# A change to a kernel

A Trainium2 kernel in raw Bass. Each change is traced through the code before it is run; then its result is given, and at the end why.

## The kernel

This version passes the check below.

~~~python
from contextlib import ExitStack
import concourse.bass as bass
from concourse import mybir
P = 128
QUAD = 32
WHOLE = 12
PE_TAKES = {"whole": 1.31, "group": 0.45, "fill": 0.92, "tiles": 0.33, "layer1": 2.6, "layer2": 1.75, "layer3": 0.45}
HANDS_TAKE = {"whole": 1.9, "group": 0.5, "fill": 0.35, "tiles": 0.55, "layer1": 0.6, "layer2": 0.4, "layer3": 0.3}
PACKING = 2.3
HAND_OVER = 0.25
PACK_LATER = 4
LAYERS = ("tiles", "layer1", "layer2", "layer3")
FINAL_MARGIN = 2.5
GATHER = 1.038
FIRST_LANDING = 4.8
FIRST_TABLE, PREPARED = 6.5, 11.2
def landing(count):
    return max(FIRST_LANDING + GATHER * count, 11.0 + 0.83 * count)
def plan_steps(ahead, n_whole, groups, n_chunks, n_fills):
    streams = [
        [("group", n) for n in range(len(groups))],
        [("fill", (c, f)) for c in range(n_chunks) for f in range(n_fills)],
        [(step, n_chunks - 1) for step in LAYERS],
        [(step, c) for c in range(n_chunks - 1) for step in LAYERS],
        [("whole", (k, h)) for k in range(n_whole) for h in range(2)],
    ]
    gathers = [sum(end - first for _, first, end in groups[:n + 1]) for n in range(len(groups))]
    never = float("inf")
    now, hands = 0.0, PREPARED
    done = {}
    prepared = {(k, h): FIRST_TABLE + (PREPARED - FIRST_TABLE) * k / (ahead - 1) for k in range(ahead) for h in range(2)}
    plan, banks, half_done, to_pack = [], [], False, None
    def ready(step, x):
        if step == "group":
            return never if half_done else landing(gathers[x])
        if step == "whole":
            return prepared[x]
        bank_free = done[banks[-2]] if step in ("fill", "tiles") and len(banks) > 1 else 0.0
        if step == "fill":
            needed = [("group", n) for n, (c, _, _) in enumerate(groups) if c == x[0]]
            if x[0] > 0:
                needed.append(("whole", (n_whole - 1, 1)))
        elif step == "tiles":
            needed = [("pack", x)] + [("layer1", x - 1)] * (x > 0)
        else:
            n = LAYERS.index(step)
            needed = [(LAYERS[n - 1], x)] + [(after, x - 1) for after in LAYERS[n + 1:n + 2] if x > 0]
        return max([bank_free] + [done.get(s, never) for s in needed])
    final = landing(gathers[-1]) + FINAL_MARGIN
    def start(stream):
        step, x = stream[0]
        at = max(now, ready(step, x))
        if step in ("layer1", "layer2") and x < n_chunks - 1 and streams[1] and at + PE_TAKES[step] > final:
            return never
        return at
    while any(streams):
        best = min((stream for stream in streams if stream), key=start)
        step, x = best.pop(0)
        now = max(now, ready(step, x)) + PE_TAKES[step]
        if step == "whole":
            half_done = x[1] == 0
            done[step, x] = now + HAND_OVER + HANDS_TAKE["group"]
            if x[0] + ahead < n_whole:
                hands += HANDS_TAKE[step]
                prepared[x[0] + ahead, x[1]] = hands + HAND_OVER
        else:
            free = now if step == "group" else max(now, hands)
            done[step, x] = free + HANDS_TAKE[step] + 2 * HAND_OVER
            if step != "group":
                hands = free + HANDS_TAKE[step] + HAND_OVER
        if step in ("fill", "tiles"):
            banks.append((step, x))
        plan.append((step, x, round(now, 1)))
        if step == "fill" and x[1] == n_fills - 1:
            to_pack = (x[0], len(plan) + PACK_LATER * (x[0] == 0))
        if to_pack and len(plan) >= to_pack[1]:
            c = to_pack[0]
            plan.append(("pack", c, round(hands, 1)))
            hands = max(hands, done["fill", (c, n_fills - 1)]) + PACKING
            done["pack", c] = hands + HAND_OVER
            to_pack = None
    return [(step, x) for step, x, _ in plan], plan
def slot_order(row_counts):
    small = sorted(range(len(row_counts)), key=lambda f: (row_counts[f], f))[:WHOLE]
    return sorted(small) + [f for f in range(len(row_counts)) if f not in small]
def pair_places(n_slots, at):
    places = []
    for j in range(1, n_slots, 2):
        places.append((j, at, j + 1))
        at += 2 * (j + 1)
    return places, at
def dlrm_tower_kernel(nc, dense, ids, ids_whole, tables, w1, b1, w2, b2, w3, out):
    F32, F32R, I32 = mybir.dt.float32, mybir.dt.float32r, mybir.dt.int32
    ALU, ACT = mybir.AluOpType, mybir.ActivationFunctionType
    NF = len(tables)
    NG = NF - WHOLE
    B, NDENSE = dense.shape
    H1, H2 = w2.shape
    CHUNKS = B // P
    T1, T2 = H1 // P, H2 // P
    SQ = P // QUAD
    NQ = P // SQ
    TG = 4
    GROUPS = [(c, first, min(first + TG, NF)) for c in range(CHUNKS)
              for first in range(WHOLE if c else 0, NF, TG)]
    B1 = B - P
    ROWBUFS = 2
    TABLEBUFS = 5
    PARTBUFS = 3
    AHEAD = PARTBUFS - 1
    FILLG = 8
    FILLS = NQ // FILLG
    TROWS = tables[0].shape[0]
    BLOCKS = -(-TROWS // P)
    TP = TROWS // BLOCKS
    assert all(t.shape[0] == TROWS for t in tables[:WHOLE]) and TP * BLOCKS == TROWS
    PLACES, NPACKED = pair_places(NF, NDENSE)
    KT = -(-NPACKED // P)
    KSIZE = [min(P, NPACKED - k * P) for k in range(KT)]
    HALF = T1 // 2
    assert HALF == T2 == 2 and NF <= QUAD and NF % 2 == 1
    ACT_BLOCKS = 2
    DVE_BLOCKS = BLOCKS - ACT_BLOCKS
    HALVES = [list(range(h * DVE_BLOCKS // 2, (h + 1) * DVE_BLOCKS // 2)) + [DVE_BLOCKS + h] for h in range(2)]
    assert ACT_BLOCKS == 2 and DVE_BLOCKS % 2 == 0
    plan = plan_steps(AHEAD, WHOLE, GROUPS, CHUNKS, FILLS)[0]
    turns = [(step, x[0] if step == "whole" else x) for step, x in plan
             if step == "group" or step == "whole" and x[1] == 1]
    def groups_of(c):
        return [n for n in range(len(GROUPS)) if GROUPS[n][0] == c]
    turn_at = {t: n for n, t in enumerate(turns)}
    fills = [(step, x) for step, x in plan if step in ("fill", "tiles")]
    fill_at = {t: n for n, t in enumerate(fills)}
    with ExitStack() as ctx:
        def sb(name, shape, dt=F32):
            return ctx.enter_context(nc.sbuf_tensor(name, shape, dt))
        def psum(name, shape):
            return ctx.enter_context(nc.psum_tensor(name, shape, F32))
        def sem(name):
            return ctx.enter_context(nc.semaphore(name))
        ids_sb = sb("ids_sb", [P, NF + (CHUNKS - 1) * NG], I32)
        ident = sb("ident", [P, P])
        rows = sb("rows", [P, ROWBUFS, NF, P])
        rows_t = sb("rows_t", [P, CHUNKS, P, NF])
        ids_wide = sb("ids_wide", [TP, TABLEBUFS, B1], I32)
        row_no = sb("row_no", [TP, BLOCKS])
        minus_row_no = sb("minus_row_no", [TP, BLOCKS])
        distance = sb("distance", [TP, ACT_BLOCKS, B1])
        table_sb = sb("table_sb", [TP, TABLEBUFS, BLOCKS * P])
        table_hi = sb("table_hi", [TP, PARTBUFS, BLOCKS * P], F32R)
        table_lo = sb("table_lo", [TP, PARTBUFS, BLOCKS * P], F32R)
        onehot = sb("onehot", [TP, PARTBUFS, BLOCKS, B1], F32R)
        prods = sb("prods", [P, NF, NQ])
        packed = sb("packed", [P, CHUNKS, NPACKED])
        packed_t = sb("packed_t", [P, KT, P])
        w1_sb = sb("w1_sb", [P, KT, H1])
        w2_sb = sb("w2_sb", [P, T1, H2])
        w3_sb = sb("w3_sb", [P, T2])
        b1_sb = sb("b1_sb", [P, T1])
        b2_sb = sb("b2_sb", [P, T2])
        h1_sb = sb("h1_sb", [P, T1, P])
        h2_sb = sb("h2_sb", [P, T2, P])
        y_sb = sb("y_sb", [1, B])
        turned_ps = [psum(f"turned_ps{i}", [P, TG, P]) for i in range(2)]
        ids_ps = [psum(f"ids_ps{i}", [P, B]) for i in range(2)]
        SPLIT_J = 11
        DVE_PLACES = [x for x in PLACES if x[0] < SPLIT_J]
        ACT_PLACES = [x for x in PLACES if x[0] >= SPLIT_J]
        prod_ps = [psum(f"prod_ps{i}", [P, 4, P]) for i in range(2)]
        mlp_ps = [psum("mlp_ps_dve", [P, 4, P]), psum("mlp_ps_act", [P, 4, P])]
        row_ps = ids_ps[0][0:TP, 0:BLOCKS]
        def flip_ps(c, i):
            return mlp_ps[i][:].rearrange("p a b -> p (a b)") if c == 0 else ids_ps[i][:]
        def mlp_bank(c, i):
            return turned_ps[i] if c == CHUNKS - 1 else mlp_ps[i]
        def h1_ps(c, t):
            return mlp_bank(c, t // HALF)[:, t % HALF, :]
        def h2_ps(c, u):
            return mlp_bank(c, u)[:, HALF, :]
        def y_ps(c):
            return mlp_bank(c, 0)[0:1, HALF + 1, :]
        ids_in = sem("ids_in")
        ids_wide_in = [sem(f"ids_wide_in{k}") for k in range(WHOLE)]
        table_in = [sem(f"table_in{k}") for k in range(WHOLE)]
        layer_in = sem("layer_in")
        ident_zero = sem("ident_zero")
        ident_ready = sem("ident_ready")
        row_no_ready = sem("row_no_ready")
        minus_row_no_ready = sem("minus_row_no_ready")
        pads_ready = sem("pads_ready")
        gathered = [sem(f"gathered_c{c}_s{first}") for c, first, _ in GROUPS]
        rows_placed = sem("rows_placed")
        hi_made = sem("hi_made")
        lo_made = sem("lo_made")
        distance_made = sem("distance_made")
        dve_onehot = sem("dve_onehot")
        act_onehot = sem("act_onehot")
        product_done = sem("product_done")
        turned = sem("turned")
        act_turned = sem("act_turned")
        dve_turned = sem("dve_turned")
        filled = sem("filled")
        dve_fill = sem("dve_fill")
        act_fill = sem("act_fill")
        flipped = sem("flipped")
        dve_packed = sem("dve_packed")
        act_packed = sem("act_packed")
        tiles_copied = sem("tiles_copied")
        layer1 = sem("layer1")
        dve_h1 = sem("dve_h1")
        act_h1 = sem("act_h1")
        layer2 = sem("layer2")
        dve_h2 = sem("dve_h2")
        act_h2 = sem("act_h2")
        layer3 = sem("layer3")
        y_copied = sem("y_copied")
        y_out = sem("y_out")
        LAYER_IN = 16 * 6
        def wait(eng, semaphore, value):
            if value > 0:
                eng.wait_ge(semaphore, value)
        def bank(step, x):
            return prod_ps[fill_at[step, x] % 2]
        def fill_bank(x):
            return bank("fill", x)[:].rearrange("p a b -> p (a b)")[:, 0:FILLG * QUAD].rearrange(
                "p (m j) -> p m j", j=QUAD)
        def dve_turns(n):
            return n > turn_at["whole", WHOLE - 1] and n % 2 == 1
        def wait_turns(eng, n):
            by_dve = sum(dve_turns(i) for i in range(n + 1))
            eng.wait_ge(act_turned, n + 1 - by_dve)
            wait(eng, dve_turned, by_dve)
        def copy_group(copy, n):
            c, first, end = GROUPS[n]
            return copy(rows_t[:, c, :, first:end],
                        turned_ps[turn_at["group", n] % 2][:, 0:end - first, :].rearrange("d f b -> d b f"))
        def bank_free(eng, step, x):
            n = fill_at[step, x] - 2
            if n >= 0:
                before, y = fills[n]
                if before == "tiles":
                    eng.wait_ge(tiles_copied, y + 1)
                else:
                    eng.wait_ge((dve_fill, act_fill)[y[1] % 2], FILLS // 2 * y[0] + y[1] // 2 + 1)
        block = ctx.enter_context(nc.Block())
        @block.sync
        def _(sp):
            sp.dma_start(ids_sb[:], ids).then_inc(ids_in, 16)
            for k in range(WHOLE):
                if k >= TABLEBUFS:
                    sp.wait_ge(lo_made, k - TABLEBUFS + 1)
                    sp.wait_ge(dve_onehot, 2 * (k - TABLEBUFS + 1))
                    sp.wait_ge(distance_made, ACT_BLOCKS * (k - TABLEBUFS + 1))
                sp.dma_start(ids_wide[:, k % TABLEBUFS, :],
                             ids_whole[k:k + 1, :].to_broadcast([TP, B1])).then_inc(ids_wide_in[k], 16)
                sp.dma_start(table_sb[:, k % TABLEBUFS, :],
                             tables[k].rearrange("(p b) d -> p (b d)", b=BLOCKS)).then_inc(table_in[k], 16)
                if k == 7:
                    sp.dma_start(w1_sb[:], w1.rearrange("(k p) n -> p k n", p=P)).then_inc(layer_in, 16)
                    sp.dma_start(w2_sb[:], w2.rearrange("(t p) n -> p t n", p=P)).then_inc(layer_in, 16)
                    sp.dma_start(w3_sb[:], w3).then_inc(layer_in, 16)
                    sp.dma_start(b1_sb[:], b1).then_inc(layer_in, 16)
                    sp.dma_start(b2_sb[:], b2).then_inc(layer_in, 16)
                    sp.dma_start(packed[:, :, 0:NDENSE],
                                 dense.rearrange("(c p) k -> p c k", p=P)).then_inc(layer_in, 16)
            sp.wait_ge(y_copied, CHUNKS)
            sp.dma_start(out.rearrange("(a b) o -> a (b o)", a=1), y_sb[:]).then_inc(y_out, 16)
            sp.wait_ge(y_out, 16)
        @block.gpsimd
        def _(pool):
            nc.gpsimd.iota(row_no[:], pattern=[[1, BLOCKS]], base=0, channel_multiplier=BLOCKS,
                           allow_small_or_imprecise_dtypes=True).then_inc(row_no_ready, 1)
            nc.gpsimd.memset(ident[:], 0.0).then_inc(ident_zero, 1)
            pool.wait_ge(ident_zero, 1)
            nc.gpsimd.affine_select(out=ident[:], in_=ident[:], compare_op=ALU.not_equal, fill=1.0, base=0,
                                    pattern=[[-1, P]], channel_multiplier=1).then_inc(ident_ready, 1)
            pool.wait_ge(ids_in, 16)
            column = 0
            for n, (c, first, end) in enumerate(GROUPS):
                if c >= ROWBUFS:
                    pool.wait_ge(turned, 1 + max(m for m, (c1, first1, _) in enumerate(GROUPS)
                                                 if c1 == c - ROWBUFS and first1 < end))
                for slot in range(first, end):
                    nc.gpsimd.indirect_dma_start(
                        out=rows[:, c % ROWBUFS, slot, :], out_offset=None, in_=tables[slot][:, :],
                        in_offset=bass.IndirectOffsetOnAxis(ap=ids_sb[:, column:column + 1], axis=0)
                    ).then_inc(gathered[n], 16)
                    column += 1
        @block.tensor
        def _(pe):
            def turn_bank(n):
                if n >= 2:
                    wait_turns(pe, n - 2)
                return turned_ps[n % 2]
            def whole(x):
                k, h = x
                ps = turn_bank(turn_at["whole", k])
                for part, made in ((table_hi, hi_made), (table_lo, lo_made)):
                    pe.wait_ge(made, k + 1)
                    for b in HALVES[h]:
                        if part is table_hi:
                            if b < DVE_BLOCKS:
                                pe.wait_ge(dve_onehot, 2 * k + h + 1)
                            else:
                                pe.wait_ge(act_onehot, k + 1)
                        last = nc.tensor.matmul(
                            ps[:].rearrange("d a b -> d (a b)")[:, 0:B1],
                            part[:, k % PARTBUFS, b * P:(b + 1) * P], onehot[:, k % PARTBUFS, b, :],
                            start=(b == HALVES[0][0] and part is table_hi),
                            stop=(b == HALVES[1][-1] and part is table_lo))
                last.then_inc(product_done, 1)
            def group(n):
                c, first, end = GROUPS[n]
                ps = turn_bank(turn_at["group", n])
                pe.wait_ge(gathered[n], 16 * (end - first))
                for slot in range(first, end):
                    last = nc.tensor.transpose(ps[:, slot - first, :], rows[:, c % ROWBUFS, slot, :], ident[:])
                last.then_inc(turned, 1)
            def fill(x):
                c, f = x
                if f == 0:
                    needed = [turn_at["group", n] for n in groups_of(c)]
                    if c > 0:
                        needed.append(turn_at["whole", WHOLE - 1])
                    wait_turns(pe, max(needed))
                bank_free(pe, "fill", x)
                for k in range(FILLG):
                    m = FILLG * f + k
                    for s in range(SQ):
                        sample = rows_t[:, c, SQ * m + s, :]
                        last = nc.tensor.matmul(fill_bank(x)[QUAD * s:QUAD * s + NF - 1, k, 1:NF],
                                                sample[:, 0:NF - 1], sample[:, 1:NF], start=True, stop=True)
                last.then_inc(filled, 1)
            def tiles(c):
                bank_free(pe, "tiles", c)
                pe.wait_ge(dve_packed, c + 1)
                pe.wait_ge(act_packed, c + 1)
                if c == 0:
                    pe.wait_ge(layer_in, LAYER_IN)
                for k in range(KT):
                    last = nc.tensor.transpose(bank("tiles", c)[0:KSIZE[k], k, :],
                                               packed[:, c, k * P:k * P + KSIZE[k]], ident[:])
                last.then_inc(filled, 1)
            def layer1_(c):
                if c < CHUNKS - 1:
                    wait(pe, act_h2, c)
                    wait(pe, y_copied, c)
                else:
                    wait_turns(pe, len(turns) - 1)
                pe.wait_ge(tiles_copied, c + 1)
                for t in range(T1):
                    for k in range(KT):
                        last = nc.tensor.matmul(h1_ps(c, t), w1_sb[0:KSIZE[k], k, t * P:(t + 1) * P],
                                                packed_t[0:KSIZE[k], k, :], start=(k == 0), stop=(k == KT - 1))
                    if t % HALF == HALF - 1:
                        last.then_inc(layer1, 1)
            def layer2_(c):
                pe.wait_ge(dve_h1, HALF * (c + 1))
                for u in range(T2):
                    for t in range(T1):
                        if u == 0 and t >= HALF:
                            pe.wait_ge(act_h1, HALF * c + t - HALF + 1)
                        last = nc.tensor.matmul(h2_ps(c, u), w2_sb[:, t, u * P:(u + 1) * P], h1_sb[:, t, :],
                                                start=(t == 0), stop=(t == T1 - 1))
                    last.then_inc(layer2, 1)
            def layer3_(c):
                pe.wait_ge(dve_h2, c + 1)
                pe.wait_ge(act_h2, c + 1)
                for u in range(T2):
                    last = nc.tensor.matmul(y_ps(c), w3_sb[:, u:u + 1], h2_sb[:, u, :],
                                            start=(u == 0), stop=(u == T2 - 1))
                last.then_inc(layer3, 1)
            pe.wait_ge(ident_ready, 1)
            pe.wait_ge(pads_ready, 2)
            steps = {"whole": whole, "group": group, "fill": fill, "tiles": tiles,
                     "layer1": layer1_, "layer2": layer2_, "layer3": layer3_}
            for step, x in plan:
                if step in steps:
                    steps[step](x)
        def copy_fill(copy, x):
            samples = slice(x[1] * FILLG, (x[1] + 1) * FILLG)
            return copy(prods[:, 1:NF, samples].rearrange("p j m -> p m j"), fill_bank(x)[:, :, 1:NF])
        def copy_pairs(copy, c, i, j, at, width):
            first = QUAD * (j - (1, SPLIT_J)[i])
            return copy(packed[:, c, at:at + 2 * width].rearrange("p (a i) -> p a i", a=2),
                        flip_ps(c, i)[:, first:first + 2 * QUAD].rearrange("p (j i) -> p j i", i=QUAD)[:, :, 0:width])
        @block.vector
        def _(dve):
            def fill(x):
                c, f = x
                if f == 0:
                    wait(dve, flipped, 2 * c)
                if f % 2 == 0:
                    dve.wait_ge(filled, fill_at["fill", x] + 1)
                    copy_fill(nc.vector.tensor_copy, x).then_inc(dve_fill, 1)
            def group(n):
                if dve_turns(turn_at["group", n]):
                    dve.wait_ge(turned, n + 1)
                    copy_group(nc.vector.tensor_copy, n).then_inc(dve_turned, 1)
            def flip(c, i, first, end):
                at = QUAD * (first - (1, SPLIT_J)[i])
                nc.vector.transpose(flip_ps(c, i)[:, at:at + QUAD * (end - first)],
                                    prods[:, first:end, :].rearrange("p j m -> p (j m)")).then_inc(flipped, 1)
            def pack(c):
                dve.wait_ge(dve_fill, FILLS // 2 * (c + 1))
                dve.wait_ge(act_fill, FILLS // 2 * (c + 1))
                if c == 1:
                    dve.wait_ge(dve_onehot, 2 * WHOLE)
                elif c > 1:
                    dve.wait_ge(act_packed, c)
                    dve.wait_ge(dve_packed, c)
                flip(c, 1, SPLIT_J, NF)
                flip(c, 0, 1, SPLIT_J)
                dve.wait_ge(flipped, 2 * c + 2)
                for place in DVE_PLACES:
                    last = copy_pairs(nc.vector.tensor_copy, c, 0, *place)
                last.then_inc(dve_packed, 1)
            def layer1_(c):
                wait(dve, layer2, 2 * c)
                dve.wait_ge(layer1, 2 * c + 1)
                for t in range(HALF):
                    nc.vector.tensor_scalar(h1_sb[:, t, :], h1_ps(c, t), b1_sb[:, t:t + 1], 0.0,
                                            ALU.add, ALU.max).then_inc(dve_h1, 1)
            def layer2_(c):
                wait(dve, layer3, c)
                dve.wait_ge(layer2, T2 * c + 1)
                nc.vector.tensor_scalar(h2_sb[:, 0, :], h2_ps(c, 0), b2_sb[:, 0:1], 0.0,
                                        ALU.add, ALU.max).then_inc(dve_h2, 1)
            def layer3_(c):
                dve.wait_ge(layer3, c + 1)
                nc.vector.tensor_copy(y_sb[:, c * P:(c + 1) * P], y_ps(c)).then_inc(y_copied, 1)
            for ps in prod_ps:
                nc.vector.memset(ps[:], 0.0).then_inc(pads_ready, 1)
            dve.wait_ge(row_no_ready, 1)
            nc.vector.tensor_copy(row_ps, row_no[:]).then_inc(rows_placed, 1)
            dve.wait_ge(rows_placed, 1)
            def rest(k):
                dve.wait_ge(hi_made, k + 1)
                dve.wait_ge(table_in[k], 16)
                wait(dve, product_done, 2 * (k - PARTBUFS + 1))
                nc.vector.tensor_tensor(table_lo[:, k % PARTBUFS, :], table_sb[:, k % TABLEBUFS, :],
                                        table_hi[:, k % PARTBUFS, :].bitcast(F32), ALU.subtract).then_inc(lo_made, 1)
            def onehots(k, h):
                dve.wait_ge(ids_wide_in[k], 16)
                blocks = HALVES[h][:-1]
                shape = [TP, len(blocks), B1]
                nc.vector.tensor_tensor(
                    onehot[:, k % PARTBUFS, blocks[0]:blocks[-1] + 1, :],
                    ids_wide[:, k % TABLEBUFS, :].unsqueeze(1).to_broadcast(shape),
                    row_ps[:, blocks[0]:blocks[-1] + 1].unsqueeze(2).to_broadcast(shape),
                    ALU.is_equal).then_inc(dve_onehot, 1)
            def whole(x):
                k, h = x[0] + AHEAD, x[1]
                if k < WHOLE:
                    if h == 0:
                        rest(k)
                    onehots(k, h)
            for k in range(AHEAD):
                onehots(k, 0)
                onehots(k, 1)
                rest(k)
            steps = {"whole": whole, "group": group, "fill": fill, "pack": pack,
                     "layer1": layer1_, "layer2": layer2_, "layer3": layer3_}
            for step, x in plan:
                if (step, x) == ("fill", (0, 0)):
                    dve.wait_ge(layer_in, LAYER_IN)
                if step in steps:
                    steps[step](x)
        @block.scalar
        def _(act):
            def whole(x):
                k, h = x
                if h == 0 and k + AHEAD < WHOLE:
                    split(k + AHEAD)
                    distances(k + AHEAD)
                elif k + AHEAD < WHOLE:
                    onehots(k + AHEAD)
                if h == 1:
                    act.wait_ge(product_done, 2 * (k + 1))
                    nc.scalar.copy(rows_t[:, 1:, :, k].rearrange("d c b -> d (c b)"),
                                   turned_ps[turn_at["whole", k] % 2][:].rearrange("d a b -> d (a b)")[:, 0:B1]
                                   ).then_inc(act_turned, 1)
            def group(n):
                if not dve_turns(turn_at["group", n]):
                    act.wait_ge(turned, n + 1)
                    copy_group(nc.scalar.copy, n).then_inc(act_turned, 1)
            def split(k):
                act.wait_ge(table_in[k], 16)
                wait(act, product_done, 2 * (k - PARTBUFS + 1))
                nc.scalar.copy(table_hi[:, k % PARTBUFS, :], table_sb[:, k % TABLEBUFS, :]).then_inc(hi_made, 1)
            def distances(k):
                act.wait_ge(ids_wide_in[k], 16)
                wait(act, act_onehot, k)
                for i in range(ACT_BLOCKS):
                    b = DVE_BLOCKS + i
                    nc.scalar.activation(distance[:, i, :], ids_wide[:, k % TABLEBUFS, :], ACT.Abs,
                                         bias=minus_row_no[:, b:b + 1]).then_inc(distance_made, 1)
            def onehots(k):
                act.wait_ge(distance_made, ACT_BLOCKS * (k + 1))
                nc.scalar.activation(onehot[:, k % PARTBUFS, DVE_BLOCKS:BLOCKS, :], distance[:], ACT.Relu,
                                     bias=1.0, scale=-1.0).then_inc(act_onehot, 1)
            def fill(x):
                c, f = x
                if f == 0:
                    wait(act, flipped, 2 * c)
                if f % 2 == 1:
                    act.wait_ge(filled, fill_at["fill", x] + 1)
                    copy_fill(nc.scalar.copy, x).then_inc(act_fill, 1)
            def pack(c):
                act.wait_ge(flipped, 2 * c + 1)
                for place in ACT_PLACES:
                    last = copy_pairs(nc.scalar.copy, c, 1, *place)
                last.then_inc(act_packed, 1)
            def tiles(c):
                wait(act, layer1, 2 * c)
                act.wait_ge(filled, fill_at["tiles", c] + 1)
                for k in range(KT):
                    last = nc.scalar.copy(packed_t[0:KSIZE[k], k, :], bank("tiles", c)[0:KSIZE[k], k, :])
                last.then_inc(tiles_copied, 1)
            def layer1_(c):
                wait(act, layer2, 2 * c)
                act.wait_ge(layer1, 2 * c + 2)
                for t in range(HALF, T1):
                    nc.scalar.activation(h1_sb[:, t, :], h1_ps(c, t), ACT.Relu,
                                         bias=b1_sb[:, t:t + 1]).then_inc(act_h1, 1)
            def layer2_(c):
                wait(act, layer3, c)
                act.wait_ge(layer2, T2 * c + 2)
                nc.scalar.activation(h2_sb[:, 1, :], h2_ps(c, 1), ACT.Relu, bias=b2_sb[:, 1:2]).then_inc(act_h2, 1)
            act.wait_ge(row_no_ready, 1)
            nc.scalar.activation(minus_row_no[:], row_no[:], ACT.Identity, scale=-1.0).then_inc(minus_row_no_ready, 1)
            act.wait_ge(minus_row_no_ready, 1)
            for k in range(AHEAD):
                distances(k)
                split(k)
                onehots(k)
            steps = {"whole": whole, "group": group, "fill": fill, "pack": pack, "tiles": tiles,
                     "layer1": layer1_, "layer2": layer2_}
            for n, (step, x) in enumerate(plan):
                if step == "fill" and x == (0, 0):
                    act.wait_ge(layer_in, LAYER_IN)
                if step in steps:
                    steps[step](x)
def kernel(**inputs):
    import numpy as np
    import concourse.bacc as bacc
    from concourse.bass_utils import run_bass_kernel_spmd
    a = {k: np.asarray(v) for k, v in inputs.items()}
    B, NF = a["ids"].shape
    order = slot_order([a[f"tbl_{f}"].shape[0] for f in range(NF)])
    ids = a["ids"][:, order].reshape(B // P, P // QUAD, QUAD, NF).transpose(0, 2, 1, 3).reshape(B // P, P, NF)
    n_dense = a["dense_ctx"].shape[1]
    places, n_packed = pair_places(NF, n_dense)
    n_rows = a["W_top1"].shape[0]
    w1 = np.zeros((-(-n_packed // P) * P, a["W_top1"].shape[1]), a["W_top1"].dtype)
    for first, at, width in places:
        for j in (first, first + 1):
            for i in range(j):
                lo, hi = sorted((order[i], order[j]))
                w1[at + (j - first) * width + i] = a["W_top1"][hi * (hi - 1) // 2 + lo]
    w1[:n_dense] = a["W_top1"][n_rows - n_dense:]
    arrays = {
        "dense": a["dense_ctx"],
        "ids": np.ascontiguousarray(np.concatenate([ids[0]] + [ids[c][:, WHOLE:] for c in range(1, B // P)], axis=1)),
        "ids_whole": np.ascontiguousarray(ids[1:, :, :WHOLE].transpose(2, 0, 1).reshape(WHOLE, B - P)),
        "w1": w1, "w2": a["W_top2"],
        "w3": np.ascontiguousarray(a["W_top3"].reshape(-1, P).T),
        "b1": np.ascontiguousarray(a["b_top1"].reshape(-1, P).T),
        "b2": np.ascontiguousarray(a["b_top2"].reshape(-1, P).T),
        **{f"tbl_{f}": a[f"tbl_{f}"] for f in range(NF)},
    }
    nc = bacc.Bacc("TRN2", target_bir_lowering=False, num_devices=1)
    ap = {k: nc.dram_tensor(f"in_{k}", v.shape, mybir.dt.from_np(v.dtype), kind="ExternalInput").ap()
          for k, v in arrays.items()}
    out = nc.dram_tensor("out_y", (B, 1), mybir.dt.float32, kind="ExternalOutput").ap()
    dlrm_tower_kernel(nc, ap["dense"], ap["ids"], ap["ids_whole"], [ap[f"tbl_{f}"] for f in order],
                      ap["w1"], ap["b1"], ap["w2"], ap["b2"], ap["w3"], out)
    r = run_bass_kernel_spmd(nc, [{f"in_{k}": v for k, v in arrays.items()}], core_ids=[0])
    return r.results[0]["out_y"]
~~~

## The check

Each version is built for the chip and then run in the instruction-level simulator with its race detector on. The run must end, and the outputs must be finite and agree with the reference within bounds. A version can fail by a data race, a semaphore race, a deadlock, NaN or inf, wrong values, a read of memory that it has not written, or a refusal by the build. The simulator fills memory that was never written with NaN and refuses most reads of bytes that still belong to an earlier tile.

## Change 1, to the kernel above

~~~diff
--- before.py
+++ after.py
@@ -3,12 +3,12 @@
 from concourse import mybir
 P = 128
 QUAD = 32
-WHOLE = 12
+WHOLE = 11
 PE_TAKES = {"whole": 1.31, "group": 0.45, "fill": 0.92, "tiles": 0.33, "layer1": 2.6, "layer2": 1.75, "layer3": 0.45}
 HANDS_TAKE = {"whole": 1.9, "group": 0.5, "fill": 0.35, "tiles": 0.55, "layer1": 0.6, "layer2": 0.4, "layer3": 0.3}
 PACKING = 2.3
 HAND_OVER = 0.25
-PACK_LATER = 4
+PACK_LATER = 0
 LAYERS = ("tiles", "layer1", "layer2", "layer3")
 FINAL_MARGIN = 2.5
 GATHER = 1.038
~~~

### Trace

**Step 1. Hunks.**
- `WHOLE` 12 → 11. It alters `slot_order`, `NG`, the first slot of `GROUPS` for chunks above 0, the width of `ids_sb`, the counts of `ids_wide_in` and `table_in`, the whole-table loops, the shape of `ids_whole`, and the plan.
- `PACK_LATER` 4 → 0. It alters where ("pack", 0) stands in the plan, hence the DVE and ACT queue order around `mlp_ps`, `prods` and `packed`.

**Step 2. Does every slot still get its rows?** Chunk 0 groups start at 0, so all slots are gathered. For later chunks `range(WHOLE if c else 0, NF, TG)` starts at 11: [11,15), [15,19), up to NF. The whole path writes `rows_t[:, 1:, :, k]` for k = 0..10. Together these cover 0..NF-1 without overlap. On the host, `ids[c][:, WHOLE:]` and `[:, :, :WHOLE]` use the same constant, and `column += 1` walks NF + 3·NG columns when CHUNKS is 4. `w1` is permuted through `order` from the same `slot_order`. The equal-row assert now covers 11 of the smallest tables, a subset of the former 12. Values stay right.

**Step 3. Is a row buffer overwritten too early?** Group boundaries no longer coincide between chunk 0 (8, 12, 16) and chunk 2 (11, 15, 19). The gather of [11,15) waits for the last chunk-0 group with `first1 < end`: first1 = 12 < 15, so [8,12) and [12,16) have both been transposed. [15,19) includes 16 < 19. The last group has end = NF, which takes in every chunk-0 group. Chunk 3 over chunk 1 has identical boundaries. That `wait_ge(turned, ...)` closes it.

**Step 4. Table ring on SP.** At k = 5 it waits `lo_made` 1, `dve_onehot` 2, `distance_made` 2; at k = 10, 6, 12, 12. The k == 7 branch still runs, so `layer_in` reaches 96. It needs tables 0..2 consumed, that is whole(0,0) and (0,1) on the hands ahead of `wait_ge(layer_in, LAYER_IN)` at fill(0,0). Fill(0,0) needs all chunk-0 groups, with `landing` of at least 11.0 + 0.83·NF; the first whole is prepared at 6.5, so wholes stand well ahead. No cycle here.

**Step 5. Whole pipeline.** Step (k,h) prepares k+2; the last is whole(8,·) for table 10. `rest(10)` waits `product_done` 16, meaning tables 0..7, the former user of slot 10 % 3 = 1 (table 7) included. PE waits `dve_onehot` up to 22, and `pack(1)` waits `2 * WHOLE` = 22, exactly what is issued. In `plan_steps`, `prepared` is filled at k+2 before it is looked up.

**Step 6. Can the plan choose a `never` step?** With a half whole open, groups are never, but the second half is finite. Otherwise groups or wholes are finite until exhausted; then fills are finite, their needs being done. With zero delay `len(plan) >= to_pack[1]` holds at once, so pack 0 is recorded and `done["pack", 0]` exists. The order remains topological.

**Step 7. Does the earlier pack(0) deadlock?** DVE `pack(0)` waits `dve_fill` 2 and `act_fill` 2 if FILLS is 4 (32/8). Both sets of copies come earlier in plan order, and the PE fills do too. ACT pack waits `flipped` 1, from the first flip of DVE's pack. Later wholes merely queue behind; their products are not needed by these fills. PE may stall on onehots, but DVE reaches them after finishing pack. There is no backward edge.

**Step 8. Does the earlier pack collide in PSUM?** Chunk 0 flips into `mlp_ps[1]` then `mlp_ps[0]`. Wholes use `turned_ps`, and `row_ps` lives in `ids_ps[0]`; all are different tensors. DVE writes `mlp_ps[0]` while ACT reads `mlp_ps[1]`: different banks, as the Trainium skill's collision rule requires. PE's first MLP write, layer1(0), waits `tiles_copied` 1, which follows both packed waits. Chunk 1 overwrites `prods` only after `flipped` 2.

**Step 9. Bank parity.** If tiles(0) lands elsewhere among wholes, `fill_at` and `bank_free` recompute together, choosing `tiles_copied` or the fill counters. Stale pad rows are finite, after `memset` or earlier writes, and pairs read only i < j. `dve_turns` and `wait_turns` likewise derive from the new `turns`; each engine's increments follow plan order.

**Step 10. Space.** `ids_sb` grows by three int32 columns, 12 bytes per partition; there are two semaphores fewer. NF and TROWS are not printed, so no total can be formed.

**Step 11. Forecast.** No fault found. The riskiest access is the gather of [11,15) into the reused row buffer, closed by the `first1 < end` wait; next is the early flip, closed by `act_fill` and `tiles_copied`. A pass is expected.

Verdict before the run: it passes the check (chance of passing: 92 in 100).

### Result

The version passed the check.

## Why change 1 passed

A near version deadlocked:

~~~text
DeadlockException: Deadlock detected!
simulate(): machine quiescent with 40 timeline(s) still parked — deadlock:
  Core 0: DVE waits for an instruction of its own.
  Core 0: DVE is stuck at I-1570 (EventSemaphore, just before kernel.py:382): flipped (Sem161) is 0 and must be >= 2. DVE I-1574 (StreamTranspose, kernel.py:402) would add 1, but comes 3 instructions after this wait, on the same engine; 7 more instructions
~~~

From that version to this one:

~~~diff
--- before.py
+++ after.py
@@ -9,5 +9,5 @@
 PACKING = 2.3
 HAND_OVER = 0.25
-PACK_LATER = 4
+PACK_LATER = 0
 LAYERS = ("tiles", "layer1", "layer2", "layer3")
 FINAL_MARGIN = 2.5
~~~

The place that could break is DVE's queue order around chunk 0's pack. `fill` for (1, 0) runs `wait(dve, flipped, 2 * c)`, which is `flipped` >= 2, and both increments come from the two `flip` calls in DVE's own `pack(0)`. DVE follows the plan in order, so ("pack", 0) must stand before ("fill", (1, 0)).

`ready` does not enforce this: besides a free bank, a fill needs only its chunk's groups and, for later chunks, the last whole. The position comes from `len(plan) + PACK_LATER * (x[0] == 0)`. With `PACK_LATER = 0` the test `if to_pack and len(plan) >= to_pack[1]` holds in the iteration that appends chunk 0's last fill, so nothing slips between.

The near version differs only in `PACK_LATER = 4`, with `WHOLE` also 11. Its message shows `flipped` at 0 against a needed 2, and the StreamTranspose that would add 1 standing later on DVE itself: fill (1, 0) got into the four-entry gap. That the shorter whole stream let it in is likely; the plan is not printed. The kernel with 12 and 4 passed, so there pack 0 must have come first. The rule comes from the code and the message.

On a chip. No chip run of this version is shown, and a pass in the simulator leaves that open.

The trace in hindsight. The forecast was right. Step 6 decided it by finding that with zero delay the test "holds at once, so pack 0 is recorded", and step 8 noted that chunk 1 waits for `flipped` 2. The two were not joined: no step asked whether fill (1, 0) could precede pack 0 on DVE, and step 7's "no backward edge" was argued from chunk 0 fills and wholes alone. The early flip was treated as a PSUM risk, whereas here the early place is what prevents the hang. One detail of step 9 is false: pairs do not read only i < j. For each odd j, `copy_pairs` with `width` j + 1 also packs i = j, which meets a row of `w1` left at zero; it is not a pad row, so the step's conclusion stands. The pass settles, in the simulator, the gather reuse of step 3 and the table ring of steps 4 and 5; step 10 formed no space total, as NF and TROWS are not printed, and the build accepted the version.

To carry over. When a constant changes a generated plan that several in-order queues follow, check for every wait whose increment comes from the same engine that the plan puts the producer first, and whether the planner's readiness rules or only the constants ensure it.
